# A change to a kernel

A Trainium2 kernel in raw Bass. Each change is traced through the code before it is run; then its result is given, and at the end why.

## The inputs

From the reference program:

~~~python
kernel_name = 'mk_adaln_ffn_d2_seqx_r2_0e5e32'
~~~

The reference program's inputs, by name, type and shape:

~~~text
x: float32 [32, 128, 1024]
itok_B_1_198: int32 [32]
itok_B_0_6: int32 [32]
L0_cond_weights: float32 [200, 128, 128]
L0_ffn_gate_w: float32 [64, 1024]
L0_ffn_wg: float32 [64, 1024, 384]
L0_ffn_wu: float32 [64, 1024, 384]
L0_ffn_wd: float32 [64, 384, 1024]
L1_cond_W: float32 [1024, 1024]
L1_cond_A: float32 [8, 16, 1024]
L1_cond_Bm: float32 [8, 1024, 16]
L1_cond_scalings: float32 [8]
L1_ffn_base_w: float32 [1024, 1024]
L1_ffn_base_b: float32 [1024]
L1_ffn_router_w: float32 [8, 1024]
L1_ffn_router_b: float32 [8]
L1_ffn_lora_A: float32 [8, 1024, 16]
L1_ffn_lora_B: float32 [8, 16, 1024]
~~~

## The kernel

This version passes the check below. Parts that the changes do not touch are left out, as marked.

~~~python
from contextlib import ExitStack
import concourse.bass as bass
from concourse import mybir
F32 = mybir.dt.float32
F32R = mybir.dt.float32r
BF16 = mybir.dt.bfloat16
I32 = mybir.dt.int32
ALU = mybir.AluOpType
ACT = mybir.ActivationFunctionType
AX_X = mybir.AxisListType.X
P = 128
NB = 32
D = 1024
E = 64
I = 384
CAP = 256
TOK = NB * P
ROW = D + E
NA = 8
R = 16
NX = D + NA + NA * R
CG = [(0, 384), (384, 768), (768, NX)]
UN = 1536
NRAW = 4
NHL = 8
NY = 4
ZMIN = -87.8
# ... lines 28 to 37 stand in the diff
    out_r = out.rearrange("b c t -> (b c) t")
    w0_r = w0.rearrange("s c d -> (s c) d")
    yd = nc.dram_tensor("yd", (TOK + 2 * P, ROW), F32, kind="Internal").ap()
    acc = nc.dram_tensor("accd", (TOK + 2 * P, D), F32, kind="Internal").ap()
    tab = nc.dram_tensor("tabd", (E * NB + 1, P), F32, kind="Internal").ap()
    tab_v = tab[0:E * NB, :].rearrange("(e i) t -> i e t", i=NB)
    with ExitStack() as ctx:
        def sb(name, shape, dt, stack=None):
            return (stack or ctx).enter_context(nc.sbuf_tensor(name, shape, dt))
        def sem(name):
            return ctx.enter_context(nc.semaphore(name))
        ps = ctx.enter_context(nc.psum_tensor("ps", [P, 8, 512], F32))
        def bank(b, a=0, z=512, p=P):
            return ps[0:p, b, a:z]
        ident = sb("ident", [P, P], F32)
        tri = sb("tri", [P, P], BF16)
        ones = sb("ones", [P, P], BF16)
        slot = sb("slot", [P, 2], F32)
# ... lines 56 to 62 left out
        laR = sb("laR", [P, 8, NA, R], F32)
        bmR = sb("bmR", [P, 8, NA, R], F32)
        moe = ExitStack()
        raw = sb("raw", [P, NRAW, UN], F32, moe)
# ... lines 67 to 79 stand in the diff
        adi = sb("adi", [P, NB], I32, rt)
# ... lines 81 to 96 stand in the diff
        XL = sb("XL", [P, 2, 2, 8, P], F32R, moe)
        sil = sb("sil", [P, 2, I], F32, moe)
# ... lines 99 to 126 stand in the diff
        rb = sb("rb", [P, NA], F32)
        xaH = sb("xaH", [P, 2, 2 * P], F32R)
        xaL = sb("xaL", [P, 2, 2 * P], F32R)
        lg2 = sb("lg2", [P, NA], F32)
# ... lines 131 to 134 left out
        e2 = sb("e2", [P, 2, NA], F32)
        g2 = sb("g2", [P, NA], F32)
        sm2 = sb("sm2", [P, 2], F32)
        gate = sb("gate", [P, NA], F32)
# ... lines 139 to 141 left out
        osb = sb("osb", [P, 3, D], F32)
        d_small, d_bc, d_gw, d_la = sem("d_small"), sem("d_bc"), sem("d_gw"), sem("d_la")
        d_z = sem("d_z")
# ... lines 145 to 156 stand in the diff
        s_f, s_fh, s_fl = sem("s_f"), sem("s_fh"), sem("s_fl")
        s_sl, s_hp, s_out, s_tok, s_wc = sem("s_sl"), sem("s_hp"), sem("s_out"), sem("s_tok"), sem("s_wc")
        d_g = [sem(f"d_g{i}") for i in range(2)]
        d_xg = [sem(f"d_xg{i}") for i in range(2)]
        d_sc = sem("d_sc")
        d_bw = [sem(f"d_bw{i}") for i in range(2)]
        d_wr = [sem(f"d_wr{i}") for i in range(2)]
        s_bf, s_bh, s_bl, s_wh, s_wl = sem("s_bf"), sem("s_bh"), sem("s_bl"), sem("s_wh"), sem("s_wl")
        s_m, s_mh, s_ml = sem("s_m"), sem("s_mh"), sem("s_ml")
        d_ab, d_bi = sem("d_ab"), sem("d_bi")
        d_x1 = [sem(f"d_x1{i}") for i in range(6)]
        d_o = [sem(f"d_o{i}") for i in range(3)]
        s_at, s_ath, s_atl, s_lbh, s_lbl = sem("s_at"), sem("s_ath"), sem("s_atl"), sem("s_lbh"), sem("s_lbl")
        s_xf, s_xh, s_xl = sem("s_xf"), sem("s_xh"), sem("s_xl")
        s_xa, s_xah, s_xal = sem("s_xa"), sem("s_xah"), sem("s_xal")
        s_mm, s_z2, s_e2, s_mg, s_mt, s_mth, s_mtl = [sem(n) for n in ("s_mm", "s_z2", "s_e2", "s_mg", "s_mt", "s_mth", "s_mtl")]
        s_lo, s_fin, s_pb, s_pad = sem("s_lo"), sem("s_fin"), sem("s_pb"), sem("s_pad")
        units, pos = [], {}
# ... lines 175 to 183 left out
        def unit_src(n):
            k, e = units[n]
            h = 0 if k[1] == "A" else UN
# ... lines 187 to 191 left out
        def wait_retired(eng, n):
            k, e = units[n]
            if k[0] == "d":
# ... lines 195 to 200 stand in the diff
        for e in range(E):
            if e + 1 < E:
# ... lines 203 to 207 left out
            return ap1.rearrange("(a n) -> a n", a=1).to_broadcast([P, n])
        block = ctx.enter_context(nc.Block())
# ... lines 210 to 216 stand in the diff
                              scal[a:a + 1].rearrange("(a n) -> a n", a=1).to_broadcast([R, 1])).then_inc(d_bc, 16)
            def load_unit(n):
# ... lines 219 to 232 stand in the diff
                        eng.wait_ge(d_as[i % 4], 16 * (i // 4))
                    eng.dma_start(xt[:, i % 4, :], x_r[i * P:(i + 1) * P, :]).then_inc(d_x[i % 4], 16)
                if i == 3:
# ... lines 236 to 287 stand in the diff
                    eng.dma_start(out_r[(t - 6) * P:(t - 5) * P, :], osb[:, t % 3, :]).then_inc(d_o[t % 3], 16)
                if t < NB:
                    eng.dma_start(x1[:, t % 6, :], acc[t * P:(t + 1) * P, :]).then_inc(d_x1[t % 6], 16)
# ... lines 291 to 293 left out
        def _(eng):
            ch = Count(eng, s_pc)
            eng.memset(ident[:, :], 0.0)
            eng.memset(ones[:, :], 1.0)
            ch.link(eng.memset(tri[:, :], 1.0))
            eng.affine_select(out=ident[:, :], in_=ident[:, :], compare_op=ALU.not_equal, fill=1.0,
                              base=0, pattern=[[-1, P]], channel_multiplier=1)
            eng.affine_select(out=tri[:, :], in_=tri[:, :], compare_op=ALU.is_ge, fill=0.0,
                              base=0, pattern=[[1, P]], channel_multiplier=-1)
            eng.iota(pf[:, :], [[0, 1]], base=0, channel_multiplier=1, allow_small_or_imprecise_dtypes=True)
            eng.iota(slot[:, :], [[P, 2]], base=0, channel_multiplier=1, allow_small_or_imprecise_dtypes=True)
            eng.iota(dum[:, :], [[P, 2]], base=TOK, channel_multiplier=1, allow_small_or_imprecise_dtypes=True)
            eng.iota(e32[:, :, :], [[0, 2], [NB, E]], base=0, channel_multiplier=0,
# ... lines 307 to 324 stand in the diff
                for c in range(2):
                    eng.indirect_dma_start(G[:, e % 2, c, :], None, tab,
                                           bass.IndirectOffsetOnAxis(ap=rowi[:, c * E + e:c * E + e + 1], axis=0))\
                       .then_inc(d_g[e % 2], 16)
            def gather_x(e):
# ... lines 330 to 333 left out
                for c in range(2):
                    eng.indirect_dma_start(Xg[:, e % 2, c, :], None, yd,
                                           bass.IndirectOffsetOnAxis(ap=toki[:, c * E + e:c * E + e + 1], axis=0))\
                       .then_inc(d_xg[e % 2], 16)
            def scatter(e):
                if e >= 1:
                    eng.wait_ge(d_sc, 32 * e)
                for c in range(2):
                    eng.wait_ge(s_out, 4 * e + 2 * c + 2)
# ... lines 343 to 356 left out
            eng.wait_ge(d_sc, 32 * E)
            eng.wait_ge(d_bi, 32)
            for t in range(NB):
                eng.wait_ge(d_x1[t % 6], 16 * (t // 6 + 1))
                eng.wait_ge(s_xf, 2 * (t + 1))
                eng.tensor_tensor(x1[:, t % 6, :], x1[:, t % 6, :], bias[:, :], ALU.add).then_inc(s_pb, 1)
        @block.tensor
        def _(eng):
# ... lines 365 to 371 stand in the diff
                eng.wait_ge(d_x[i % 4], 16 * (i // 4 + 1))
# ... lines 373 to 379 stand in the diff
                for f in range(2):
                    n = 2 * i + f
                    if n >= 2:
                        eng.wait_ge(s_yT, n - 1)
                    for q in range(4):
                        k = 4 * f + q
                        mm = eng.transpose(bank(2 + f, q * P, (q + 1) * P), yrow[:, i % NY, k * P:(k + 1) * P],
                                           ident[:, :])
                    mm.then_inc(s_T, 1)
            def logits(i):
                if i == 0:
# ... lines 391 to 397 stand in the diff
            def counts(i):
                eng.wait_ge(s_mask, 2 * i + 2)
# ... lines 400 to 409 stand in the diff
                    condition(i)
                if 1 <= i <= NB:
# ... lines 412 to 416 left out
            def turn_x(e, j):
                q = fq[("x", e, j)]
                c, h = divmod(j, 2)
                if j == 0:
                    eng.wait_ge(d_xg[e % 2], 32 * (e // 2 + 1))
# ... lines 422 to 428 stand in the diff
                    mm = eng.transpose(bank(6 + q % 2, r * P, (r + 1) * P), Xg[:, e % 2, c, k * P:(k + 1) * P],
                                       ident[:, :])
                mm.then_inc(s_f, 1)
            def turn_h(e, c):
# ... lines 433 to 435 left out
                for j in range(3):
                    mm = eng.transpose(bank(6 + q % 2, j * P, (j + 1) * P), prod[:, c, j, :], ident[:, :])
                mm.then_inc(s_f, 1)
            def up(e):
# ... lines 440 to 442 left out
                for k in range(8):
                    half = "A" if k < 4 else "B"
                    n = pos[("u" + half, e)]
                    if k % 4 == 0:
                        eng.wait_ge(s_L, n + 1)
                    o = (k % 4) * I
                    gs, us = (n - 1) % NHL, n % NHL
                    for c in range(2):
                        ops = [(XH, HR, gs, 0), (XH, HR, us, 1), (XH, LR, gs, 0), (XH, LR, us, 1),
                               (XL, HR, gs, 0), (XL, HR, us, 1)]
                        for m, (X, Wt, s, g) in enumerate(ops):
                            mm = eng.matmul(bank(2 * c + g, 0, I), X[:, e % 2, c, k, :], Wt[:, s, o:o + I],
# ... lines 455 to 459 left out
            def down(e):
                eng.wait_ge(s_fl, fq[("h", e, 1)] + 1)
                eng.wait_ge(s_L, pos[("dB", e)] + 1)
                for c in range(2):
                    for h in range(2):
                        o = 4 * e + 2 * c + h
                        if o >= 2:
                            eng.wait_ge(s_out, o - 1)
                        for j in range(3):
# ... lines 469 to 471 left out
                            for m, (X, Wt) in enumerate([(hH, HR), (hL, HR), (hH, LR)]):
                                mm = eng.matmul(bank(4 + h), X[:, c, j, :], Wt[:, s, f:f + 512],
                                                start=(j == 0 and m == 0), stop=(j == 2 and m == 2))
                        mm.then_inc(s_dn, 1)
            for j in range(4):
                turn_x(0, j)
            for e in range(E):
                up(e)
                if e >= 1:
                    down(e - 1)
# ... lines 482 to 504 stand in the diff
                eng.wait_ge(s_wl, k + 1)
                if k >= 2:
                    eng.wait_ge(s_ml, k - 1)
                b0 = 3 * (k % 2)
                for q in range(8):
                    for m, (X, Y) in enumerate([(WH, BH), (WH, BL), (WL, BH)]):
                        for g, (a, z) in enumerate(CG):
                            mm = eng.matmul(bank(b0 + g, 0, z - a), X[:, k % 2, q, :], Y[:, q, a:z],
                                            start=(q == 0 and m == 0), stop=(q == 7 and m == 2))
                mm.then_inc(s_m, 1)
            eng.wait_ge(d_ab, 32)
            for f in range(2):
                for r in range(4):
                    k = 4 * f + r
                    mm = eng.transpose(bank(6 + f, r * P, (r + 1) * P), ar[:, k * P:(k + 1) * P], ident[:, :])
                mm.then_inc(s_at, 1)
            def turn_t(t, f):
# ... lines 522 to 528 left out
                for r in range(4):
                    k = 4 * f + r
                    mm = eng.transpose(bank(6, r * P, (r + 1) * P), x1[:, t % 6, k * P:(k + 1) * P], ident[:, :])
# ... lines 532 to 561 left out
            for t in range(NB):
# ... lines 563 to 570 left out
                for k in range(9):
# ... lines 572 to 577 left out
                    for m, (X, Y) in enumerate(ops):
                        for n, (a, z) in enumerate(CG):
                            mm = eng.matmul(bank(b0 + n, 0, z - a), X, Y[:, k, a:z],
                                            start=(k == 0 and m == 0), stop=(k == 8 and m == 2))
                    if k == 8:
                        mm.then_inc(s_mm, 1)
# ... lines 584 to 594 left out
        def _(eng):
            def evac_y(i):
                if i >= NY:
                    eng.wait_ge(d_ys[i % NY], 16 * (i // NY))
# ... lines 599 to 625 stand in the diff
                if n >= NHL:
                    wait_retired(eng, n - NHL)
                eng.activation(HR[:, n % NHL, :], raw[:, n % NRAW, :], ACT.Copy).then_inc(s_H, 1)
            def high_x(e, j):
# ... lines 630 to 632 left out
                eng.activation(XH[:, e % 2, c, 4 * h:4 * h + 4, :], bank(6 + q % 2), ACT.Copy).then_inc(s_fh, 1)
            def high_h(e, c):
                q = fq[("h", e, c)]
                eng.wait_ge(s_f, q + 1)
                eng.activation(hH[:, c, :, :], bank(6 + q % 2, 0, I), ACT.Copy).then_inc(s_fh, 1)
# ... lines 638 to 653 left out
            for e in range(E + 1):
# ... lines 655 to 674 left out
                    split("dB", e)
                if e >= 1:
# ... lines 677 to 684 stand in the diff
                eng.wait_ge(s_bf, n + 1)
                if n == 0:
                    eng.activation(BH[:, :, D:D + NA], bank(6, 0, 64).rearrange("p (q a) -> p q a", q=8), ACT.Copy)\
                       .then_inc(s_bh, 1)
# ... lines 689 to 704 stand in the diff
                eng.activation(MH[:, k, 0:768].rearrange("p (g n) -> p g n", g=2), ps[:, b0:b0 + 2, 0:384], ACT.Copy)
                eng.activation(MH[:, k, 768:NX], bank(b0 + 2, 0, NX - 768), ACT.Copy).then_inc(s_mh, 1)
            high_w(0)
            high_w(1)
            for k in range(9):
                high_m(k)
# ... lines 711 to 717 stand in the diff
            def high_t(t, f):
                eng.wait_ge(s_xf, 2 * t + f + 1)
                g, o = t // 2, (t % 2) * P
                eng.activation(xTH[:, g % 2, 4 * f:4 * f + 4, o:o + P], bank(6).rearrange("p (k n) -> p k n", k=4),
                               ACT.Copy).then_inc(s_xh, 1)
            def high_a(g):
                eng.wait_ge(s_xa, g + 1)
                for o in range(2):
                    b = 2 * g + o
                    eng.activation(xaH[:, g % 2, o * P:(o + 1) * P], bank(7, o * P, (o + 1) * P), ACT.Copy,
                                   scale=mk[:, b:b + 1]).then_inc(s_xah, 1)
            def exp2(t):
# ... lines 730 to 732 left out
                eng.activation(e2[:, t % 2, :], z2[:, 0:NA], ACT.Exp).then_inc(s_e2, 1)
# ... lines 734 to 756 left out
        def _(eng):
            ch = Count(eng, s_dv)
# ... lines 759 to 765 stand in the diff
            eng.wait_ge(s_gt, 1)
            eng.tensor_copy(gT[:, :, 0:E], bank(4).rearrange("p (k e) -> p k e", k=8)).then_inc(s_gte, 1)
            eng.wait_ge(d_bc, 16 * 9)
            ch.link(eng.tensor_scalar(mkt[:, 0, :], adi[:, :], -float(R), pf[:, 0:1], ALU.mult, ALU.add))
            ch.link(eng.tensor_scalar(mkt[:, 1, :], mkt[:, 0, :], 0.0, scp[:, 0:1], ALU.is_ge, ALU.mult))
            eng.scalar_tensor_tensor(mk[:, :], mkt[:, 0, :], R - 0.5, mkt[:, 1, :], ALU.is_le, ALU.mult)
            def evac_t(i, f):
                eng.wait_ge(s_T, 2 * i + f + 1)
# ... lines 774 to 821 stand in the diff
            eng.engine_nop().then_inc(s_idx, 1)
            def split(k, e):
                n = pos[(k, e)]
                eng.wait_ge(s_H, n + 1)
                eng.tensor_tensor(LR[:, n % NHL, :], raw[:, n % NRAW, :], HR[:, n % NHL, :].bitcast(F32),
                                  ALU.subtract).then_inc(s_L, 1)
            def low_x(e, j):
# ... lines 829 to 831 left out
                eng.tensor_tensor(XL[:, e % 2, c, 4 * h:4 * h + 4, :].rearrange("p k n -> p (k n)"),
                                  bank(6 + q % 2),
                                  XH[:, e % 2, c, 4 * h:4 * h + 4, :].rearrange("p k n -> p (k n)").bitcast(F32),
                                  ALU.subtract).then_inc(s_fl, 1)
# ... lines 836 to 871 left out
            for e in range(E + 1):
# ... lines 873 to 887 left out
                if e < E:
                    product(e, 0)
# ... lines 890 to 895 stand in the diff
            for n in range(17):
                eng.wait_ge(s_bh, n + 2)
                if n == 0:
                    ins = eng.tensor_tensor(BL[:, :, D:D + NA], bank(6, 0, 64).rearrange("p (q a) -> p q a", q=8),
                                            BH[:, :, D:D + NA].bitcast(F32), ALU.subtract)
# ... lines 901 to 912 stand in the diff
                eng.wait_ge(s_mh, k + 1)
                b0 = 3 * (k % 2)
                eng.tensor_tensor(ML[:, k, 0:768].rearrange("p (g n) -> p g n", g=2), ps[:, b0:b0 + 2, 0:384],
                                  MH[:, k, 0:768].rearrange("p (g n) -> p g n", g=2).bitcast(F32), ALU.subtract)
                eng.tensor_tensor(ML[:, k, 768:NX], bank(b0 + 2, 0, NX - 768), MH[:, k, 768:NX].bitcast(F32),
                                  ALU.subtract).then_inc(s_ml, 1)
            low_w(0)
            low_w(1)
            for k in range(9):
                low_m(k)
# ... lines 923 to 929 stand in the diff
                eng.tensor_tensor(ATL[:, 4 * f:4 * f + 4, :].rearrange("p k n -> p (k n)"), bank(6 + f),
                                  ATH[:, 4 * f:4 * f + 4, :].rearrange("p k n -> p (k n)").bitcast(F32),
                                  ALU.subtract).then_inc(s_atl, 1)
            def low_t(t, f):
# ... lines 934 to 936 left out
                eng.tensor_tensor(xTL[a], bank(6).rearrange("p (k n) -> p k n", k=4), xTH[a].bitcast(F32),
                                  ALU.subtract).then_inc(s_xl, 1)
            def low_a(g):
                for o in range(2):
# ... lines 941 to 943 left out
                    eng.scalar_tensor_tensor(xaL[a], bank(7, o * P, (o + 1) * P), mk[:, b:b + 1], xaH[a].bitcast(F32),
                                             ALU.mult, ALU.subtract).then_inc(s_xal, 1)
# ... lines 946 to 1021 left out
~~~

## The check

Each version is built for the chip and then run in the instruction-level simulator with its race detector on. The run must end, and the outputs must be finite and agree with the reference within bounds. A version can fail by a data race, a semaphore race, a deadlock, NaN or inf, wrong values, a read of memory that it has not written, or a refusal by the build. The simulator fills memory that was never written with NaN and refuses most reads of bytes that still belong to an earlier tile. The race detector takes semaphore waits and drains, with what follows from them, as order. Queue order serves between TensorE's matmuls and transposes, except in the row-tile case below; on another engine it does not order a compute instruction's write after an earlier compute instruction's read, whatever the distance. It also counts as data races, when nothing orders them, two engines on one PSUM bank and 32-partition quadrant, reads included; two matmuls from different row tiles of one tiling mode into one bank and quadrant; and two Pool instructions in which different Q7 cores both read or both write the same 16 partitions, the cores being counted from each operand's start partition. A wait on an engine's compute instruction covers its earlier compute instructions. Most reads of SBUF or PSUM bytes last written under another tensor's name are refused, padding included.

## Change 1, to the kernel above

~~~diff
--- before.py
+++ after.py
@@ -28,10 +28,12 @@
 class Count:
     def __init__(self, eng, sem):
         self.eng, self.sem, self.n = eng, sem, 0
-    def link(self, ins):
+    def mark(self, ins):
         self.n += 1
         ins.then_inc(self.sem, 1)
-        self.eng.wait_ge(self.sem, self.n)
+        return self.n
+    def link(self, ins):
+        self.eng.wait_ge(self.sem, self.mark(ins))
 def adaln_ffn_kernel(nc, x, cond, adap, w0, gate_w, wg, wu, wd, W, A, Bm, scal,
                      base_w, base_b, router_w, router_b, lora_A, lora_B, out):
     x_r = x.rearrange("b c t -> (b c) t")
@@ -67,13 +69,15 @@
         HR = sb("HR", [P, NHL, UN], F32R, moe)
         LR = sb("LR", [P, NHL, UN], F32R, moe)
         rt = ExitStack()
-        wall = sb("wall", [P, NB, P], F32, rt)
+        wall = sb("wall", [P, 16, P], F32, rt)
         xt = sb("xt", [P, 4, D], F32, rt)
-        yrow = sb("yrow", [P, NY, ROW], F32, rt)
+        yrow = sb("yrow", [P, NY, D], F32, rt)
+        wy = sb("wy", [P, NB, E], F32, rt)
         yT = sb("yT", [P, 2, 8, P], F32, rt)
         gT = sb("gT", [P, 8, P], F32, rt)
-        gw = sb("gw", [E, D], F32, rt)
-        zrow = sb("zrow", [P, ROW], F32, rt)
+        gw = raw[0:E, 0, 0:D]
+        ZW = ROW // 4
+        zrow = sb("zrow", [P, ZW], F32, rt)
         e32 = sb("e32", [P, 2, E], F32, rt)
         tacc = sb("tacc", [P, 2, E], F32, rt)
         condi = sb("condi", [P, NB], I32, rt)
@@ -81,16 +85,19 @@
         cidx = sb("cidx", [P, NB], I32, rt)
         scp = sb("scp", [P, 1], F32, rt)
         mkt = sb("mkt", [P, 3, NB], F32, rt)
-        m8 = sb("m8", [P, 2, 8], F32, rt)
-        zz = sb("zz", [P, 2, E], F32, rt)
-        zr = sb("zr", [P, 2, E], F32, rt)
-        eb = sb("eb", [P, 2, E], F32, rt)
-        wm = sb("wm", [P, 2, E], F32, rt)
-        sm = sb("sm", [P, 2, 2], F32, rt)
-        mask = sb("mask", [P, 2, E], BF16, rt)
-        macc = sb("macc", [P, 3, E], BF16, rt)
-        ct = sb("ct", [E, 2, P], F32, rt)
-        cb = sb("cb", [P, 2, E], F32, rt)
+        lgs = sb("lgs", [P, 4, E], F32, rt)
+        m8 = sb("m8", [P, 4, 8], F32, rt)
+        z8 = sb("z8", [P, 4, 8], F32, rt)
+        zz = sb("zz", [P, 4, E], F32, rt)
+        zr = sb("zr", [P, 4, E], F32, rt)
+        eb = sb("eb", [P, 4, E], F32, rt)
+        wm = sb("wm", [P, 4, E], F32, rt)
+        sm = sb("sm", [P, 4], F32, rt)
+        rc = sb("rc", [P, 4], F32, rt)
+        mask = sb("mask", [P, 4, E], BF16, rt)
+        macc = sb("macc", [P, 4, E], BF16, rt)
+        ct = sb("ct", [E, 4, P], F32, rt)
+        cb = sb("cb", [P, 4, E], F32, rt)
         rt.close()
         Xg = sb("Xg", [P, 2, 2, ROW], F32, moe)
         XH = sb("XH", [P, 2, 2, 8, P], F32R, moe)
@@ -99,28 +106,27 @@
         prod = sb("prod", [P, 2, 3, P], F32, moe)
         hH = sb("hH", [P, 2, 3, P], F32R, moe)
         hL = sb("hL", [P, 2, 3, P], F32R, moe)
-        ot = sb("ot", [P, 2, D], F32, moe)
         G = sb("G", [P, 2, 2, P], F32, moe)
         Gj = sb("Gj", [P, P], F32, moe)
         cnt = sb("cnt", [P, 2], F32, moe)
+        ot = sb("ot", [P, 2, D], F32, moe)
         moe.close()
+        x1 = sb("x1", [P, 6, D], F32)
         MH = sb("MH", [P, 9, NX], F32R)
         ML = sb("ML", [P, 9, NX], F32R)
         pre = ExitStack()
+        WH = sb("WH", [P, 2, 8, P], F32R, pre)
+        WL = sb("WL", [P, 2, 8, P], F32R, pre)
         BH = sb("BH", [P, 8, NX], F32R, pre)
         BL = sb("BL", [P, 8, NX], F32R, pre)
-        bw = sb("bw", [P, 2, D], F32, pre)
-        wr = sb("wr", [P, 2, 8, P], F32, pre)
-        WH = sb("WH", [P, 2, 8, P], F32R, pre)
-        WL = sb("WL", [P, 2, 8, P], F32R, pre)
         pre.close()
-        x1 = sb("x1", [P, 6, D], F32)
+        ar, lb = x1[:, 4, :], x1[:, 5, :]
+        def wr(k):
+            return x1[:, 2 + k % 2, :].rearrange("p (q d) -> p q d", q=8)
         xTH = sb("xTH", [P, 2, 8, 2 * P], F32R)
         xTL = sb("xTL", [P, 2, 8, 2 * P], F32R)
-        ar = sb("ar", [P, D], F32)
         ATH = sb("ATH", [P, 8, P], F32R)
         ATL = sb("ATL", [P, 8, P], F32R)
-        lb = sb("lb", [P, D], F32)
         lbH = sb("lbH", [P, D], F32R)
         lbL = sb("lbL", [P, D], F32R)
         bias = sb("bias", [P, D], F32)
@@ -145,12 +151,14 @@
         d_x = [sem(f"d_x{i}") for i in range(4)]
         d_as = [sem(f"d_as{i}") for i in range(4)]
         d_ys = [sem(f"d_ys{i}") for i in range(NY)]
-        d_ts = [sem(f"d_ts{i}") for i in range(2)]
+        d_ts = [sem(f"d_ts{i}") for i in range(4)]
+        d_wy = sem("d_wy")
+        s_lgc = sem("s_lgc")
         d_w = [sem(f"d_w{i}") for i in range(4)]
         s_pc, s_cst, s_cidx, s_dv, s_zr = sem("s_pc"), sem("s_cst"), sem("s_cidx"), sem("s_dv"), sem("s_zr")
         s_gt, s_gte = sem("s_gt"), sem("s_gte")
         s_Y, s_yr, s_T, s_yT, s_lg = sem("s_Y"), sem("s_yr"), sem("s_T"), sem("s_yT"), sem("s_lg")
-        s_z, s_e, s_rt, s_wy, s_mask, s_cum = sem("s_z"), sem("s_e"), sem("s_rt"), sem("s_wy"), sem("s_mask"), sem("s_cum")
+        s_z, s_e, s_wy, s_mask, s_cum = sem("s_z"), sem("s_e"), sem("s_wy"), sem("s_mask"), sem("s_cum")
         s_cte, s_cb, s_idx = sem("s_cte"), sem("s_cb"), sem("s_idx")
         d_raw = [sem(f"d_raw{i}") for i in range(NRAW)]
         s_H, s_L, s_k, s_dn = sem("s_H"), sem("s_L"), sem("s_k"), sem("s_dn")
@@ -195,6 +203,7 @@
                 eng.wait_ge(s_dn, 4 * (e + 1))
             else:
                 eng.wait_ge(s_k, 2 * e + (1 if k[1] == "A" else 2))
+        BF = [6, 7, 0, 1, 2, 3, 4, 5]
         fq = {}
         for j in range(4):
             fq[("x", 0, j)] = len(fq)
@@ -210,7 +219,7 @@
         @block.sync
         def _(eng):
             eng.dma_start(condi[:, :], bcast(cond, NB)).then_inc(d_small, 16)
-            eng.dma_start(gw[:, :], gate_w).then_inc(d_gw, 16)
+            eng.dma_start(gw, gate_w).then_inc(d_gw, 16)
             eng.dma_start(adi[:, :], bcast(adap, NB)).then_inc(d_bc, 16)
             for a in range(NA):
                 eng.dma_start(scp[R * a:R * a + R, :],
@@ -219,14 +228,7 @@
                 if n >= NRAW:
                     eng.wait_ge(s_L, n - NRAW + 1)
                 eng.dma_start(raw[:, n % NRAW, :], unit_src(n)).then_inc(d_raw[n % NRAW], 16)
-            def store_y(i):
-                eng.wait_ge(s_yr, 2 * i + 2)
-                eng.wait_ge(s_wy, i + 1)
-                eng.dma_start(yd[i * P:(i + 1) * P, :], yrow[:, i % NY, :]).then_inc(d_ys[i % NY], 16)
-            def store_t(i):
-                eng.wait_ge(s_cte, i + 1)
-                eng.dma_start(tab_v[i], ct[:, i % 2, :]).then_inc(d_ts[i % 2], 16)
-            for i in range(NB + 4):
+            for i in range(NB + 1):
                 if i < NB:
                     if i >= 4:
                         eng.wait_ge(s_Y, 2 * (i - 3))
@@ -236,52 +238,55 @@
                     eng.wait_ge(s_zr, 1)
                     for c in range(2):
                         r0 = TOK + c * P
-                        eng.dma_start(yd[r0:r0 + P, :], zrow[:, :]).then_inc(d_z, 16)
-                        eng.dma_start(acc[r0:r0 + P, :], zrow[:, 0:D]).then_inc(d_z, 16)
+                        for q in range(4):
+                            eng.dma_start(yd[r0:r0 + P, q * ZW:(q + 1) * ZW], zrow[:, :]).then_inc(d_z, 16)
+                            eng.dma_start(acc[r0:r0 + P, q * 256:(q + 1) * 256], zrow[:, 0:256]).then_inc(d_z, 16)
                     eng.dma_start(tab[E * NB:E * NB + 1, :], zrow[0:1, 0:P]).then_inc(d_z, 16)
-                if 1 <= i <= NB:
+                if i >= 1:
                     j = i - 1
                     eng.wait_ge(d_x[j % 4], 16 * (j // 4 + 1))
                     eng.dma_start(acc[j * P:(j + 1) * P, :], xt[:, j % 4, :]).then_inc(d_as[j % 4], 16)
-                if i >= 3 and i - 3 < NB:
-                    store_y(i - 3)
-                if i >= 4:
-                    store_t(i - 4)
-                if i == 22:
-                    for n in range(NRAW):
-                        load_unit(n)
-                if i == 12:
-                    for e in range(NA):
-                        with nc.allow_non_contiguous_dma(reason="64-byte rows"):
-                            eng.dma_start(laR[:, :, e, :],
-                                          lora_A[e].rearrange("(q p) r -> p q r", p=P)).then_inc(d_la, 16)
-                            eng.dma_start(bmR[:, :, e, :],
-                                          Bm[e].rearrange("(q p) r -> p q r", p=P)).then_inc(d_la, 16)
+                if i >= 24 and i % 2 == 0 and i < 24 + 2 * NRAW:
+                    load_unit((i - 24) // 2)
+                if 4 <= i < 4 + NA:
+                    e = i - 4
+                    with nc.allow_non_contiguous_dma(reason="64-byte rows"):
+                        eng.dma_start(laR[:, :, e, :],
+                                      lora_A[e].rearrange("(q p) r -> p q r", p=P)).then_inc(d_la, 16)
+                        eng.dma_start(bmR[:, :, e, :],
+                                      Bm[e].rearrange("(q p) r -> p q r", p=P)).then_inc(d_la, 16)
             for n in range(NRAW, len(units)):
                 load_unit(n)
-            eng.wait_ge(s_dn, 4 * E)
-            eng.wait_ge(s_out, 4 * E)
-            eng.wait_ge(d_sc, 32 * E)
-            eng.dma_start(bw[0:NA, 0, :], router_w).then_inc(d_bw[0], 16)
-            for k in range(2):
-                eng.dma_start(wr[:, k, :, :], W.rearrange("(q p) d -> p q d", p=P)[:, :, k * P:(k + 1) * P])\
-                   .then_inc(d_wr[k], 16)
-            for j in range(8):
-                s = (j + 1) % 2
-                if j >= 1:
-                    eng.wait_ge(s_bf, 1 + 2 * (j - 1))
-                eng.dma_start(bw[:, s, :], base_w[j * P:(j + 1) * P, :]).then_inc(d_bw[s], 16)
+            eng.wait_ge(s_L, len(units))
+            eng.dma_start(x1[0:NA, 0, :], router_w).then_inc(d_bw[0], 16)
+            eng.dma_start(x1[:, 1, :], base_w[0:P, :]).then_inc(d_bw[1], 16)
+            def load_w(k):
+                eng.dma_start(wr(k), W.rearrange("(q p) d -> p q d", p=P)[:, :, k * P:(k + 1) * P])\
+                   .then_inc(d_wr[k % 2], 16)
+            load_w(0)
+            load_w(1)
+            for j in range(1, 8):
+                eng.wait_ge(s_bf, 1 + 2 * (j - 1))
+                eng.dma_start(x1[:, (j + 1) % 2, :], base_w[j * P:(j + 1) * P, :]).then_inc(d_bw[(j + 1) % 2], 16)
+            eng.dma_start(ar, A.rearrange("a r d -> (a r) d")).then_inc(d_ab, 16)
+            eng.dma_start(lb, lora_B.rearrange("e r d -> (e r) d")).then_inc(d_ab, 16)
             for k in range(2, 8):
                 eng.wait_ge(s_wl, k - 1)
-                eng.dma_start(wr[:, k % 2, :, :], W.rearrange("(q p) d -> p q d", p=P)[:, :, k * P:(k + 1) * P])\
-                   .then_inc(d_wr[k % 2], 16)
+                load_w(k)
+            def load_x(t):
+                eng.dma_start(x1[:, t % 6, :], acc[t * P:(t + 1) * P, :]).then_inc(d_x1[t % 6], 16)
+            eng.wait_ge(d_sc, 32 * E)
+            eng.wait_ge(s_bf, 17)
+            load_x(0)
+            load_x(1)
+            eng.wait_ge(s_wl, 8)
+            load_x(2)
+            load_x(3)
             eng.wait_ge(s_m, 9)
-            eng.dma_start(ar[:, :], A.rearrange("a r d -> (a r) d")).then_inc(d_ab, 16)
-            for t in range(4):
-                eng.dma_start(x1[:, t, :], acc[t * P:(t + 1) * P, :]).then_inc(d_x1[t], 16)
             eng.dma_start(bias[:, :], bcast(base_b, D)).then_inc(d_bi, 16)
             eng.dma_start(rb[:, :], bcast(router_b, NA)).then_inc(d_bi, 16)
-            eng.dma_start(lb[:, :], lora_B.rearrange("e r d -> (e r) d")).then_inc(d_ab, 16)
+            eng.wait_ge(s_at, 2)
+            eng.wait_ge(s_lbl, 1)
             for t in range(4, NB + 6):
                 if t >= 6:
                     eng.wait_ge(s_fin, 2 * (t - 5))
@@ -307,18 +312,21 @@
                      allow_small_or_imprecise_dtypes=True).then_inc(s_cst, 1)
             eng.wait_ge(s_cidx, 1)
             for b in range(NB):
-                eng.indirect_dma_start(wall[:, b, :], None, w0_r,
+                if b >= 16:
+                    eng.wait_ge(s_Y, 2 * (b - 15))
+                eng.indirect_dma_start(wall[:, b % 16, :], None, w0_r,
                                        bass.IndirectOffsetOnAxis(ap=cidx[:, b:b + 1], axis=0))\
                    .then_inc(d_w[b // 8], 16)
             def gather_tab(e):
                 if e == 0:
-                    for s in range(2):
-                        eng.wait_ge(d_ts[s], 16 * (NB // 2))
+                    for s in range(4):
+                        eng.wait_ge(d_ts[s], 16 * (NB // 4))
+                    eng.wait_ge(d_wy, 16 * NB // 4)
                     for s in range(NY):
                         eng.wait_ge(d_ys[s], 16 * len(range(s, NB, NY)))
                     for s in range(4):
                         eng.wait_ge(d_as[s], 16 * (NB // 4))
-                    eng.wait_ge(d_z, 80)
+                    eng.wait_ge(d_z, 16 * 17)
                     eng.wait_ge(s_idx, 1)
                 if e >= 2:
                     eng.wait_ge(s_tok, 2 * (e - 1))
@@ -365,7 +373,7 @@
             eng.wait_ge(s_cst, 1)
             eng.wait_ge(d_gw, 16)
             for k in range(8):
-                mm = eng.transpose(bank(4, k * E, (k + 1) * E), gw[:, k:D:8], ident[0:E, 0:E])
+                mm = eng.transpose(bank(4, k * E, (k + 1) * E), raw[0:E, 0, k:D:8], ident[0:E, 0:E])
             mm.then_inc(s_gt, 1)
             def condition(i):
                 eng.wait_ge(d_w[i // 8], 16 * 8)
@@ -373,7 +381,7 @@
                 for h in range(2):
                     if i:
                         eng.wait_ge(s_yr, 2 * i - 1 + h)
-                    eng.matmul(bank(h), wall[:, i, :], xt[:, i % 4, h * 512:(h + 1) * 512],
+                    eng.matmul(bank(h), wall[:, i % 16, :], xt[:, i % 4, h * 512:(h + 1) * 512],
                                start=True, stop=True).then_inc(s_Y, 1)
             def turn(i):
                 eng.wait_ge(s_yr, 2 * i + 2)
@@ -391,7 +399,7 @@
                     eng.wait_ge(s_gte, 1)
                 eng.wait_ge(s_yT, 2 * i + 2)
                 if i >= 2:
-                    eng.wait_ge(s_rt, i - 1)
+                    eng.wait_ge(s_lgc, i - 1)
                 for k in range(8):
                     mm = eng.matmul(bank(4 + i % 2, 0, P), yT[:, i % 2, k, :], gT[:, k, :], start=(k == 0), stop=(k == 7))
                 mm.then_inc(s_lg, 1)
@@ -400,10 +408,10 @@
                 if i >= 2:
                     eng.wait_ge(s_cte, i - 1)
                 b = 6 + i % 2
-                eng.matmul(bank(b, 0, P, E), mask[:, i % 2, :], tri[:, :], start=True, stop=(i == 0))
+                eng.matmul(bank(b, 0, P, E), mask[:, i % 4, :], tri[:, :], start=True, stop=(i == 0))
                 if i:
-                    eng.matmul(bank(b, 0, P, E), macc[:, (i - 1) % 3, :], ones[:, :], start=False, stop=True)
-                eng.matmul(bank(b, P, P + E), ones[:, :], macc[:, i % 3, :], start=True, stop=True)\
+                    eng.matmul(bank(b, 0, P, E), macc[:, (i - 1) % 4, :], ones[:, :], start=False, stop=True)
+                eng.matmul(bank(b, P, P + E), ones[:, :], macc[:, i % 4, :], start=True, stop=True)\
                    .then_inc(s_cum, 1)
             for i in range(NB + 4):
                 if i < NB:
@@ -422,7 +430,6 @@
                 if q >= 2:
                     eng.wait_ge(s_fl, q - 1)
                 else:
-                    eng.wait_ge(s_rt, NB)
                     eng.wait_ge(s_cte, NB)
                 for r in range(4):
                     k = 4 * h + r
@@ -482,23 +489,26 @@
                 for c in range(2):
                     turn_h(e, c)
             down(E - 1)
-            eng.wait_ge(s_out, 4 * E)
             eng.wait_ge(s_hp, 2 * E)
             eng.wait_ge(s_fl, len(fq))
             eng.wait_ge(d_bw[0], 16)
             for q in range(8):
-                mm = eng.transpose(bank(6, q * NA, (q + 1) * NA), bw[0:NA, 0, q * P:(q + 1) * P], ident[0:NA, 0:NA])
+                mm = eng.transpose(bank(BF[0], q * NA, (q + 1) * NA), x1[0:NA, 0, q * P:(q + 1) * P],
+                                   ident[0:NA, 0:NA])
             mm.then_inc(s_bf, 1)
             for j in range(8):
                 s = (j + 1) % 2
                 eng.wait_ge(d_bw[s], 16 * (1 + (j + 1) // 2 if s == 0 else j // 2 + 1))
                 for f in range(2):
                     n = 1 + 2 * j + f
-                    if n >= 2:
-                        eng.wait_ge(s_bl, n)
+                    if n == 6:
+                        eng.wait_ge(s_out, 4 * E)
+                    if n >= 8:
+                        eng.wait_ge(s_bl, n - 6)
                     for r in range(4):
                         q = 4 * f + r
-                        mm = eng.transpose(bank(6 + n % 2, r * P, (r + 1) * P), bw[:, s, q * P:(q + 1) * P], ident[:, :])
+                        mm = eng.transpose(bank(BF[n % 8], r * P, (r + 1) * P), x1[:, s, q * P:(q + 1) * P],
+                                           ident[:, :])
                     mm.then_inc(s_bf, 1)
             eng.wait_ge(s_bl, 18)
             for k in range(9):
@@ -599,27 +609,49 @@
                     eng.wait_ge(s_T, 2 * (i - NY) + 2)
                 for h in range(2):
                     eng.wait_ge(s_Y, 2 * i + h + 1)
-                    eng.activation(yrow[:, i % NY, 0:D].rearrange("q (k p) -> q p k", k=8)[:, 64 * h:64 * h + 64, :],
+                    eng.activation(yrow[:, i % NY, :].rearrange("q (k p) -> q p k", k=8)[:, 64 * h:64 * h + 64, :],
                                    bank(h).rearrange("q (p k) -> q p k", k=8), ACT.Copy).then_inc(s_yr, 1)
+            def store_y(i):
+                eng.wait_ge(s_yr, 2 * i + 2)
+                eng.dma_start(yd[i * P:(i + 1) * P, 0:D], yrow[:, i % NY, :]).then_inc(d_ys[i % NY], 16)
+            def copy_l(i):
+                eng.wait_ge(s_lg, i + 1)
+                if i >= 4:
+                    eng.wait_ge(s_z, i - 3)
+                eng.activation(lgs[:, i % 4, :], bank(4 + i % 2, 0, E), ACT.Copy).then_inc(s_lgc, 1)
             def exps(i):
                 eng.wait_ge(s_z, i + 1)
-                if i >= 2:
-                    eng.wait_ge(s_wy, i - 1)
-                eng.activation(eb[:, i % 2, :], zz[:, i % 2, :], ACT.Exp).then_inc(s_e, 1)
-            def evac_c(i):
+                eng.activation(eb[:, i % 4, :], zz[:, i % 4, :], ACT.Exp).then_inc(s_e, 1)
+            def copy_c(i):
                 eng.wait_ge(s_cum, i + 1)
-                if i >= 2:
-                    eng.wait_ge(d_ts[i % 2], 16 * (i // 2))
-                    eng.wait_ge(s_cb, i - 1)
-                eng.activation(ct[:, i % 2, :], bank(6 + i % 2, 0, P, E), ACT.Copy)
-                eng.activation(cb[:, i % 2, :], bank(6 + i % 2, P, P + E), ACT.Copy).then_inc(s_cte, 1)
-            for i in range(NB + 4):
+                if i >= 4:
+                    eng.wait_ge(d_ts[i % 4], 16 * (i // 4))
+                    eng.wait_ge(s_cb, i - 3)
+                eng.activation(ct[:, i % 4, :], bank(6 + i % 2, 0, P, E), ACT.Copy)
+                eng.activation(cb[:, i % 4, :], bank(6 + i % 2, P, P + E), ACT.Copy).then_inc(s_cte, 1)
+            def store_c(i):
+                eng.wait_ge(s_cte, i + 1)
+                eng.dma_start(tab_v[i], ct[:, i % 4, :]).then_inc(d_ts[i % 4], 16)
+            def store_w(i):
+                eng.wait_ge(s_wy, i + 1)
+                a = i - 3
+                eng.dma_start(yd[a * P:(i + 1) * P, D:ROW].rearrange("(b q) e -> q b e", q=P),
+                              wy[:, a:i + 1, :]).then_inc(d_wy, 16)
+            for i in range(NB + 8):
+                if 3 <= i < NB + 3:
+                    copy_l(i - 3)
+                if 4 <= i < NB + 4:
+                    exps(i - 4)
+                if 5 <= i < NB + 5:
+                    copy_c(i - 5)
                 if i < NB:
                     evac_y(i)
-                if 3 <= i <= NB + 2:
-                    exps(i - 3)
-                if i >= 4:
-                    evac_c(i - 4)
+                if 1 <= i <= NB:
+                    store_y(i - 1)
+                if 6 <= i < NB + 6:
+                    store_c(i - 6)
+                if i >= 8 and (i - 7) % 4 == 0:
+                    store_w(i - 8)
             def split(k, e):
                 n = pos[(k, e)]
                 eng.wait_ge(d_raw[n % NRAW], 16 * (n // NRAW + 1))
@@ -677,8 +709,16 @@
                     result(e - 1, 1, 0)
                     result(e - 1, 1, 1)
             eng.wait_ge(s_dn, 4 * E)
-            eng.wait_ge(d_sc, 32 * E)
             eng.wait_ge(d_la, 16 * 16)
+            def high_w(k):
+                if k < 8:
+                    eng.wait_ge(d_wr[k % 2], 16 * (k // 2 + 1))
+                    src = wr(k)
+                else:
+                    src = bmR[:, :, :, :].rearrange("p q a r -> p q (a r)")
+                if k >= 2:
+                    eng.wait_ge(s_m, k - 1)
+                eng.activation(WH[:, k % 2, :, :], src, ACT.Copy).then_inc(s_wh, 1)
             eng.activation(BH[:, :, D + NA:NX], laR[:, :, :, :].rearrange("p q a r -> p q (a r)"), ACT.Copy)\
                .then_inc(s_bh, 1)
             for n in range(17):
@@ -689,16 +729,7 @@
                 else:
                     j, f = divmod(n - 1, 2)
                     eng.activation(BH[:, 4 * f:4 * f + 4, j * P:(j + 1) * P],
-                                   bank(6 + n % 2).rearrange("p (q n) -> p q n", q=4), ACT.Copy).then_inc(s_bh, 1)
-            def high_w(k):
-                if k < 8:
-                    eng.wait_ge(d_wr[k % 2], 16 * (k // 2 + 1))
-                    src = wr[:, k % 2, :, :]
-                else:
-                    src = bmR[:, :, :, :].rearrange("p q a r -> p q (a r)")
-                if k >= 2:
-                    eng.wait_ge(s_m, k - 1)
-                eng.activation(WH[:, k % 2, :, :], src, ACT.Copy).then_inc(s_wh, 1)
+                                   bank(BF[n % 8]).rearrange("p (q n) -> p q n", q=4), ACT.Copy).then_inc(s_bh, 1)
             def high_m(k):
                 eng.wait_ge(s_m, k + 1)
                 b0 = 3 * (k % 2)
@@ -711,7 +742,7 @@
                 if k + 2 < 9:
                     high_w(k + 2)
             eng.wait_ge(d_ab, 32)
-            eng.activation(lbH[:, :], lb[:, :], ACT.Copy).then_inc(s_lbh, 1)
+            eng.activation(lbH[:, :], lb, ACT.Copy).then_inc(s_lbh, 1)
             for f in range(2):
                 eng.wait_ge(s_at, f + 1)
                 eng.activation(ATH[:, 4 * f:4 * f + 4, :], bank(6 + f), ACT.Copy).then_inc(s_ath, 1)
@@ -759,7 +790,7 @@
             eng.memset(zrow[:, :], 0.0).then_inc(s_zr, 1)
             eng.memset(gT[:, :, :], 0.0)
             eng.memset(tacc[:, :, :], 0.0)
-            ch.link(eng.memset(sm[:, :, :], 0.0))
+            ch.link(eng.memset(sm[:, :], 0.0))
             eng.wait_ge(d_small, 16)
             eng.wait_ge(s_cst, 1)
             eng.tensor_scalar(cidx[:, :], condi[:, :], float(P), pf[:, 0:1], ALU.mult, ALU.add).then_inc(s_cidx, 1)
@@ -774,48 +805,76 @@
                 if i >= 2:
                     eng.wait_ge(s_lg, i - 1)
                 eng.tensor_copy(yT[:, i % 2, 4 * f:4 * f + 4, :], bank(2 + f)).then_inc(s_yT, 1)
-            def route(i):
-                b = i % 2
-                lg = bank(4 + b, 0, E)
-                eng.wait_ge(s_lg, i + 1)
-                ch.link(eng.max(m8[:, 0, :], lg))
-                eng.tensor_scalar(m8[:, 1, :], m8[:, 0, :], m8[:, 0, 0:1], ZMIN, ALU.subtract, ALU.max)
-                eng.tensor_scalar(zz[:, b, :], lg, m8[:, 0, 0:1], ZMIN, ALU.subtract, ALU.max).then_inc(s_z, 1)
-                ch.link(eng.tensor_copy(sm[:, 1, 0:1], m8[:, 0, 0:1]))
-                ch.link(eng.match_replace(zr[:, b, :], m8[:, 1, :], zz[:, b, :], 1.0))
-                if i >= 2:
-                    eng.wait_ge(s_cum, i - 1)
+            seen = {}
+            def top(i):
+                eng.wait_ge(s_lgc, i + 1)
+                seen["m", i] = ch.mark(eng.max(m8[:, i % 4, :], lgs[:, i % 4, :]))
+            def shift(i):
+                eng.wait_ge(s_dv, seen["m", i])
+                b = i % 4
+                eng.tensor_scalar(z8[:, b, :], m8[:, b, :], m8[:, b, 0:1], ZMIN, ALU.subtract, ALU.max)
+                eng.tensor_scalar(zz[:, b, :], lgs[:, b, :], m8[:, b, 0:1], ZMIN, ALU.subtract, ALU.max)\
+                   .then_inc(s_z, 1)
+            def choose(i):
+                eng.wait_ge(s_z, i + 1)
+                b = i % 4
+                seen["r", i] = ch.mark(eng.match_replace(zr[:, b, :], z8[:, b, :], zz[:, b, :], 1.0))
+            def marks(i):
+                eng.wait_ge(s_dv, seen["r", i])
+                b = i % 4
+                if i >= 4:
+                    eng.wait_ge(s_cum, i - 2)
                 eng.tensor_scalar(mask[:, b, :], zr[:, b, :], 0.5, None, ALU.is_ge).then_inc(s_mask, 1)
                 if i:
-                    eng.scalar_tensor_tensor(macc[:, i % 3, :], zr[:, b, :], 0.5, macc[:, (i - 1) % 3, :],
+                    eng.wait_ge(s_mask, 2 * i)
+                    eng.scalar_tensor_tensor(macc[:, b, :], zr[:, b, :], 0.5, macc[:, (i - 1) % 4, :],
                                              ALU.is_ge, ALU.add).then_inc(s_mask, 1)
                 else:
-                    eng.tensor_scalar(macc[:, 0, :], zr[:, b, :], 0.5, None, ALU.is_ge).then_inc(s_mask, 1)
+                    eng.tensor_scalar(macc[:, 0, :], zr[:, 0, :], 0.5, None, ALU.is_ge).then_inc(s_mask, 1)
             def weigh(i):
-                b = i % 2
+                b = i % 4
                 eng.wait_ge(s_e, i + 1)
-                ch.link(eng.scalar_tensor_tensor(wm[:, b, :], zr[:, b, :], 0.5, eb[:, b, :], ALU.is_ge, ALU.mult,
-                                                 accum_out=sm[:, 0, 0:1]))
-                ch.link(eng.reciprocal(sm[:, 0, 1:2], sm[:, 0, 0:1]))
-                eng.tensor_scalar(yrow[:, i % NY, D:ROW], wm[:, b, :], sm[:, 0, 1:2], None, ALU.mult).then_inc(s_wy, 1)
+                seen["w", i] = ch.mark(eng.scalar_tensor_tensor(
+                    wm[:, b, :], zr[:, b, :], 0.5, eb[:, b, :], ALU.is_ge, ALU.mult, accum_out=sm[:, b:b + 1]))
+            def invert(i):
+                eng.wait_ge(s_dv, seen["w", i])
+                b = i % 4
+                seen["c", i] = ch.mark(eng.reciprocal(rc[:, b:b + 1], sm[:, b:b + 1]))
+            def share(i):
+                eng.wait_ge(s_dv, seen["c", i])
+                b = i % 4
+                eng.tensor_scalar(wy[:, i, :], wm[:, b, :], rc[:, b:b + 1], None, ALU.mult).then_inc(s_wy, 1)
             def tiles(i):
                 eng.wait_ge(s_cte, i + 1)
-                eng.scalar_tensor_tensor(tacc[:, 0, :], cb[:, i % 2, :], slot[:, 0:1], tacc[:, 0, :],
+                if i:
+                    eng.wait_ge(s_cb, i)
+                eng.scalar_tensor_tensor(tacc[:, 0, :], cb[:, i % 4, :], slot[:, 0:1], tacc[:, 0, :],
                                          ALU.is_le, ALU.add)
-                ch.link(eng.scalar_tensor_tensor(tacc[:, 1, :], cb[:, i % 2, :], slot[:, 1:2], tacc[:, 1, :],
-                                                 ALU.is_le, ALU.add))
-                eng.engine_nop().then_inc(s_cb, 1)
-            for i in range(NB + 4):
+                eng.scalar_tensor_tensor(tacc[:, 1, :], cb[:, i % 4, :], slot[:, 1:2], tacc[:, 1, :],
+                                         ALU.is_le, ALU.add).then_inc(s_cb, 1)
+            for i in range(NB + 8):
+                a = i - 3
+                if 0 <= a < NB:
+                    top(a)
                 if 1 <= i <= NB:
                     evac_t(i - 1, 0)
+                if 0 <= a < NB:
+                    shift(a)
+                if 0 <= i - 6 < NB:
+                    tiles(i - 6)
+                if 0 <= a - 1 < NB:
+                    weigh(a - 1)
+                if 0 <= a < NB:
+                    choose(a)
+                if 0 <= a - 1 < NB:
+                    invert(a - 1)
+                if 1 <= i <= NB:
                     evac_t(i - 1, 1)
-                if 2 <= i <= NB + 1:
-                    route(i - 2)
-                    eng.engine_nop().then_inc(s_rt, 1)
-                if 3 <= i <= NB + 2:
-                    weigh(i - 3)
-                if i >= 4:
-                    tiles(i - 4)
+                if 0 <= a < NB:
+                    marks(a)
+                if 0 <= a - 1 < NB:
+                    share(a - 1)
+            eng.wait_ge(s_cb, NB)
             eng.tensor_scalar(t128[:, :, :], tacc[:, :, :], float(P), None, ALU.mult)
             ch.link(eng.tensor_tensor(rowi[:, :].rearrange("p (c e) -> p c e", c=2), tacc[:, :, :], e32[:, :, :],
                                       ALU.add))
@@ -890,6 +949,7 @@
                     product(e, 1)
                     split("dA", e)
                     split("dB", e)
+            eng.wait_ge(d_sc, 32 * E)
             eng.wait_ge(s_bh, 1)
             eng.tensor_tensor(BL[:, :, D + NA:NX], laR[:, :, :, :].rearrange("p q a r -> p q (a r)"),
                               BH[:, :, D + NA:NX].bitcast(F32), ALU.subtract).then_inc(s_bl, 1)
@@ -901,12 +961,12 @@
                 else:
                     j, f = divmod(n - 1, 2)
                     a = (slice(None), slice(4 * f, 4 * f + 4), slice(j * P, (j + 1) * P))
-                    ins = eng.tensor_tensor(BL[a], bank(6 + n % 2).rearrange("p (q n) -> p q n", q=4),
+                    ins = eng.tensor_tensor(BL[a], bank(BF[n % 8]).rearrange("p (q n) -> p q n", q=4),
                                             BH[a].bitcast(F32), ALU.subtract)
                 ins.then_inc(s_bl, 1)
             def low_w(k):
                 eng.wait_ge(s_wh, k + 1)
-                src = wr[:, k % 2, :, :] if k < 8 else bmR[:, :, :, :].rearrange("p q a r -> p q (a r)")
+                src = wr(k) if k < 8 else bmR[:, :, :, :].rearrange("p q a r -> p q (a r)")
                 eng.tensor_tensor(WL[:, k % 2, :, :], src, WH[:, k % 2, :, :].bitcast(F32), ALU.subtract)\
                    .then_inc(s_wl, 1)
             def low_m(k):
@@ -923,7 +983,7 @@
                 if k + 2 < 9:
                     low_w(k + 2)
             eng.wait_ge(s_lbh, 1)
-            eng.tensor_tensor(lbL[:, :], lb[:, :], lbH[:, :].bitcast(F32), ALU.subtract).then_inc(s_lbl, 1)
+            eng.tensor_tensor(lbL[:, :], lb, lbH[:, :].bitcast(F32), ALU.subtract).then_inc(s_lbl, 1)
             eng.memset(z2[:, 8:14], 1e30).then_inc(s_pad, 1)
             for f in range(2):
                 eng.wait_ge(s_ath, f + 1)
~~~

### Trace

1. Inventory, in diff order.
- `Count` gains `mark`.
- The `rt` tensors are resized: `wall` has 16 slots, `yrow` is D wide, `wy` is new, `gw` becomes a view of `raw`, and `zrow` is 272 wide. The routing scratch has four slots.
- `ot` moves last in `moe`. `x1` is first after `moe.close()`, and `bw`, `wr`, `ar`, `lb` become its slots.
- Semaphores: `d_ts` becomes four, `d_wy` and `s_lgc` are new, `s_rt` goes. The table `BF` is added.
- - Sync: the y and t stores leave, zeroing is split, unit and lora loads are spread, and the tail loads use `x1`.
- Pool: `wall` reuse waits and new totals.
- PE: `s_lgc` replaces `s_rt`, and eight banks serve the base_w turns.
- ACT: `copy_l`, `copy_c` and three stores; the `d_sc` wait goes.
- DVE: the route is cut into pieces, and `d_sc` is waited before BL.

2. Totals. `d_z`: 2*(4+4)+1 = 17 DMAs, and the wait is `16 * 17`. `d_wy`: store_w runs at i = 11, 15, ..., 39, eight times, 128, and the wait is 16*32//4 = 128. `d_ts[s]`: eight stores each, 128. `s_cb` reaches 32, as tiles runs at i = 6..37 of 40. `d_la`: 8 trips of two, 256. All agree.

3. `wall` with 16 slots. Gather b=16 waits s_Y 2, which is both halves of condition(0). b=23 waits s_Y 16, condition(7). condition(16) needs all of group 2, whose last wait is condition(7), so there is no cycle. b=31 waits 32, condition(15), the last reader of slot 15.

4. `gw` in raw slot 0. Is it overwritten before PE reads it? load_unit(0) comes at i=24, after the wait s_Y 42. The gate transposes precede every condition on PE, so that wait covers them. Closed.

5. Can the routing pipeline lock? Take trip i=10. ACT needs logits(7), z(6), cum(5), then Y(10). DVE runs top(7) on lgc(7), tiles(4), weigh(6) on e(6), and marks(7), which waits s_cum 5. PE condition(10) needs yr from ACT trip 9, which needs lg(6), z(5), cum(4). The PE loop's exact lags are left out. With `for i in range(NB + 4)`, counts can lag by three or four, and both orders resolve: marks(7) is reachable from ACT's copy_l(7), which is first in its trip. At the tail, store_w(31) at i=39 needs share(31), at DVE trip 35. No cycle.

6. Routing reuse, where DVE queue order gives no write-after-read order.
- `m8[b]`: top(i) against shift(i-4). choose(i-4) waited s_z i-3.
- `zz`, `z8`: choose(i-4) read them, and marks(i-4) waited its mark. exps(i-4) on ACT was waited by weigh(i-4) through s_e.
- `zr`: marks(i-4) is covered by `eng.wait_ge(s_mask, 2 * i)` in marks(i-3), and weigh(i-4) by invert's wait.
- `wm`, `rc`: share(i-4) is followed by the next trip's top mark, on which shift waits; that covers it. For i=31 the earlier marks suffice.
- `macc` slot i%4: PE reads it in counts(i-4) and counts(i-3), and the wait `s_cum >= i-2` is exactly counts(i-3).
- `lgs`: copy_l(i) waits s_z i-3, shift(i-4).
- `eb`: exps(i) waits z(i), issued after weigh(i-4).
- `cb`: s_cb i-3. `ct`: d_ts of the slot's previous store.
All hold.

7. Same-engine read-after-write. The Trainium skill, on the Vector engine, says the automatic DRAIN after every op does not protect a statistic used as a scalar. shift waits for the max mark, invert for weigh's accumulator, share for the reciprocal, tiles for the previous `s_cb`. The final t128 waits `s_cb, NB`. Closed.

8. PSUM banks. Banks 4 and 5 in the loop are read by copy_l, and logits(i) waits s_lgc i-1, copy_l(i-2). Removing `s_rt, NB` before turn_x leaves `s_cte, NB`, which follows every copy_l on ACT. For the router_w and base_w turns, n=0..5 take banks 6, 7, 0, 1, 2, 3 after `s_fl` and `s_hp`. From n=8 the wait is s_bl n-6; BL for turn m raises s_bl to m+2, so turn n-8 gives n-6. n=16 reuses bank 6 after s_bl 10, turn 8. The M phase waits 18.

9. Space and overlays, offsets from `raw`. x1 takes 24,576 B, exactly raw. MH ends at 66,336, ML 108,096, WH 116,288, WL 124,480, BH 161,600, BL 198,720. The moe list ends near 196,100, so the peak grows by about 2.6 KB. The persistent part has left-out lines, so the total cannot be formed; nothing printed exceeds the limit.

10. Is x1 loaded while raw is read? `eng.wait_ge(s_L, len(units))` covers every split, each of which waited s_H. Loads complete before that through d_raw. MH, ML, WH and WL lie over HR, LR and 1,600 B of Xg, and are written after s_dn.

11. BH without `d_sc` on ACT. BH spans Xg, XH and part of XL. `ot` starts near 187,900, inside BL only, and DVE waits `d_sc, 32 * E` before BL. PE readers are done at s_dn 4E. DVE's low_h is covered by down's s_fl wait. Could another engine still read Xg's weights in a result? The result bodies are left out; printed result calls are on ACT, ahead in its queue and before the s_dn wait. `s_wc` has left-out users. Nothing printed shows a late reader.

12. x1 slots in the tail. Base load j=1 (slot 0) waits s_bf 1, j=2 (slot 1) waits 3, j=7 waits 13. load_w(2) waits s_wl 1, after high_w(0) and low_w(0). ar and lb fill untouched slots. load_x(0) and (1) follow s_bf 17; 2 and 3 follow s_wl 8, low_w(7); 4 and 5 follow s_at 2 and s_lbl 1. Sync's s_m 9 wait depends on nothing later in its own queue. Slot 0 is read only on rows 0:NA after the router load.

13. The region after pre.close: xTH lies over WH and WL, lbH and bias over BH. lbH follows high_m(8), which waited s_m 9. The bias load waits s_m 9 too. Closed.

14. First overlay of rt. G, Xg and the rest are first written by Pool gathers, after d_ts, d_wy, d_ys, d_as, d_z and s_idx. s_idx follows all DVE reads, and DVE's own waits cover ACT's exps and copies. `ot` over eb, ct and cb is written after that chain.

15. Weighing. No fault is found in the printed lines. The riskiest new access is ACT's early BH write over Xg and XH, closed for PE by `eng.wait_ge(s_dn, 4 * E)`, with `ot` kept apart by DVE's `eng.wait_ge(d_sc, 32 * E)`. Residual doubt lies in the left-out result bodies and the unformed space total. The forecast is a pass.

Verdict before the run: it passes the check (chance of passing: 80 in 100).

### Result

The version passed the check.

## Why change 1 passed

A near version failed with a data race:

~~~text
RaceCondition: Single-core race (core 0)
WRITE(gT) without proper synchronization with prior op WRITE(gT) which is DVE instruction #2, but this WRITE is only synchronized with DVE instructions through #0.
Prior Instruction I-24150 : DVE Memset out=[dt.float32@gT_set:[[1024, 128], [1, 1024]]] mode=Const constant=0 
Current Instruction I-24157 : DVE TensorCopy wait:S[s_gt]>=1 out=[dt.float32@gT_set:[[1024, 128], [128, 8], [1, 64]]] in=[dt.float32@ps_set+2048:[[4096, 128], [1, 512]]]  update:S[s_gte]++1
~~~

From that version to this one:

~~~diff
--- before.py
+++ after.py
@@ -791,5 +791,5 @@
             eng.memset(gT[:, :, :], 0.0)
             eng.memset(tacc[:, :, :], 0.0)
-            eng.memset(sm[:, :], 0.0)
+            ch.link(eng.memset(sm[:, :], 0.0))
             eng.wait_ge(d_small, 16)
             eng.wait_ge(s_cst, 1)
~~~

The easiest place to break is the start of VectorE's stream. `eng.memset(gT[:, :, :], 0.0)` zeroes all of gT, and the same engine later writes columns 0:E of it with `eng.tensor_copy(gT[:, :, 0:E], ...)`. The wait between them on `s_gt` tracks TensorE; its printed chain comes from `s_cst` and `d_gw`, not from the memset. What keeps the order is the edited line `ch.link(eng.memset(sm[:, :], 0.0))`. `link` increments `s_dv` and waits for it, and by the check's rule that wait covers the earlier memsets of zrow, gT and tacc. The kernel before the change had the same link, with `sm[:, :, :]`.

The near version drops only the link. Its message names exactly this pair: the gT Memset I-24150 and the TensorCopy I-24157, which waits only `S[s_gt]>=1`, so the detector knows VectorE's work only "through #0". The deciding rule comes from the check and the message: VectorE's queue alone does not order two overlapping writes. The Trainium skill measures stale same-engine read-after-write on VectorE, not this write-after-write, so chip harm from the near version is unclear; not run there.

The rewritten routing is chained likewise, by `mark` and later waits, `s_mask`, `s_z` and `s_cb`.

The trace in hindsight. The forecast was right. Steps 6 to 8 and 10 to 12 close most reuse, but none tests the initial memset link; step 7 covers read-after-write only.

Step 9 is false: "the peak grows by about 2.6 KB". It omits the old `rt` list, which from raw's start ended at about 199,900 B; the new peak is 198,720, so it falls by about 1,200.

Step 14 is false: "G, Xg and the rest are first written by Pool gathers". Only G and Xg are; XH, for one, is written by `eng.activation(XH...`.

Steps 5 and 11 rest on left-out PE lags and result bodies. The pass settles those doubts and the space doubt for the check.

To carry over. When a kernel's start-up lines are edited, check that a completion wait still stands between an engine's memset of a buffer and the same engine's later partial overwrite of it, even if the wait hangs on a memset of another tensor.
